# A change to a kernel

A Trainium2 kernel in raw Bass. Each change is traced through the code before it is run; then its result is given, and at the end why.

## The inputs

From the reference program:

~~~python
kernel_name = 'mk_lm_tower_d2_tok_ids256_r4_c89d5e'
~~~

The reference program's inputs, by name, type and shape:

~~~text
x: int32 [128, 128]
L0_tok_embed_table: float32 [25000, 150]
L0_tok_W1: float32 [75, 64]
L0_tok_b1: float32 [64]
L0_tok_W2: float32 [75, 64]
L0_tok_b2: float32 [64]
L0_tok_Wa: float32 [64, 1]
L0_tok_ba: float32 [1]
L0_attn_Wq: float32 [64, 64]
L0_attn_bq: float32 [64]
L0_attn_Wk: float32 [64, 64]
L0_attn_bk: float32 [64]
L0_attn_Wv: float32 [64, 64]
L0_attn_bv: float32 [64]
L0_attn_Wo: float32 [64, 64]
L0_attn_bo: float32 [64]
L0_ffn_ln1_w: float32 [64]
L0_ffn_ln2_w: float32 [64]
L0_ffn_wq: float32 [64, 64]
L0_ffn_wk: float32 [32, 64]
L0_ffn_wv: float32 [32, 64]
L0_ffn_wo: float32 [64, 64]
L0_ffn_router_w: float32 [8, 64]
L0_ffn_w1: float32 [8, 170, 64]
L0_ffn_w2: float32 [8, 64, 170]
L0_ffn_w3: float32 [8, 170, 64]
L1_attn_conv_w: float32 [64, 64, 5]
L1_attn_conv_b: float32 [64]
L1_attn_sqrt_beta: float32 [1, 1, 64]
L1_attn_ln_w: float32 [64]
L1_attn_ln_b: float32 [64]
L1_attn_q_w: float32 [64, 64]
L1_attn_q_b: float32 [64]
L1_attn_k_w: float32 [64, 64]
L1_attn_k_b: float32 [64]
L1_attn_v_w: float32 [64, 64]
L1_attn_v_b: float32 [64]
L1_attn_out_w: float32 [64, 64]
L1_attn_out_b: float32 [64]
L1_attn_gammas: float32 [8, 1, 1]
L1_ffn_attention_mask: float32 [8, 1, 1, 1024]
L1_ffn_wr: float32 [64, 1]
L1_ffn_br: float32 [1]
L1_ffn_w1: float32 [64, 256]
L1_ffn_b1: float32 [256]
L1_ffn_w2: float32 [256, 64]
L1_ffn_b2: float32 [64]
~~~

## The kernel

This version passes the check below. Parts that the changes do not touch are left out, as marked.

~~~python
from contextlib import ExitStack
import concourse.bass as bass
import numpy as np
from concourse import mybir
ALU = mybir.AluOpType
ACT = mybir.ActivationFunctionType
AX = mybir.AxisListType.X
F32 = mybir.dt.float32
BF16 = mybir.dt.bfloat16
I32 = mybir.dt.int32
P = 128
D = 64
GB = 4
W = GB * P
class Signals:
    def __init__(self, mem, phase, slots, **owned):
        self.slots, self.sems = slots, {}
        self.names = {engine: text.split() for engine, text in owned.items()}
        for listed in self.names.values():
            for name in listed:
                name, _, count = name.partition("*")
# ... lines 22 to 42 left out
class Mem:
    def __init__(self, nc, ctx):
        self.nc, self.ctx, self.sems = nc, ctx, []
    def sb(self, name, shape, dt=F32):
        return self.ctx.enter_context(self.nc.sbuf_tensor(name, shape, dt))
# ... lines 48 to 52 left out
    def clear_semaphores(self):
        numbers = sorted(s.num for s in self.sems)
        with self.nc.Block() as block:
            @block.gpsimd
            def _(pool):
# ... lines 58 to 63 left out
def phase_embed_attend(nc, dram, H, ident, gathered, NB):
# ... lines 65 to 68 left out
    SLOTS = 4
# ... lines 70 to 73 left out
    with ExitStack() as ctx:
# ... lines 75 to 77 left out
        nothing = m.sb("nothing", [P, 2], I32)
# ... lines 79 to 101 left out
        mx = [m.sb(f"mx{u}", [P, GB]) for u in range(SLOTS)]
# ... lines 103 to 116 left out
        S = Signals(m, "a", SLOTS,
                    gpsimd="idx_staged settled bias_added",
                    tensor="rows0_turned rows1_turned projected x_turned y_made v_made scored p_turned attended",
                    scalar="rows0_kept gate_exp0 gate_exp log_var rstd_made xT_kept v_kept p_exp pT_kept",
                    vector="rows1_kept gate_plus gated part0 part1 h0_made stats moments centred yT_kept "
                           "max_made shifted live_made live_row inv_sum inv_live att_made h_made")
# ... lines 123 to 137 left out
        with nc.Block() as block:
            @block.sync
            def _(sp):
# ... lines 141 to 152 left out
            def _(pool):
# ... lines 154 to 177 left out
            def _(pe):
# ... lines 179 to 257 left out
            def _(act):
# ... lines 259 to 314 left out
            def _(dve):
# ... lines 316 to 345 left out
                        nc.vector.tensor_reduce(mx[u7][:], grouped(b_s[:], P), AX, ALU.max).then_inc(S["max_made"], 1)
# ... lines 347 to 403 left out
def phase_block_attention(nc, dram, H, flatT, logits, ident, NB):
    NH, HD, NKV = 4, 16, 2
    NE = dram["router"].shape[1]
# ... lines 407 to 409 left out
    HALF = W // 2
    KEPT = 6
    PT = 8
    with ExitStack() as ctx:
        m_ = Mem(nc, ctx)
# ... lines 415 to 421 left out
        hide, ident_b = m_.sb("hide", [P, P], BF16), m_.sb("ident_b", [P, P], BF16)
# ... lines 423 to 434 left out
        mx = [m_.sb(f"b_mx{u}", [P, 2, GB]) for u in range(2)]
# ... lines 436 to 443 left out
        bS = m_.ps("b_S", [P, 2, 512])
        bT, bO = m_.ps("b_T", [P, 512]), m_.ps("b_O", [P, 512])
        XA, XB = m_.ps("b_XA", [P, 2, 512]), m_.ps("b_XB", [P, 2, 512])
        loaded, ready = m_.sem("b_loaded"), m_.sem("b_ready")
        U = {name: m_.sem(f"b_{name}") for name in
             ("scored", "max_made", "shifted", "exped", "turned", "pT_kept")}
# ... lines 450 to 471 left out
        with nc.Block() as block:
            @block.sync
            def _(sp):
# ... lines 475 to 481 left out
            def _(pool):
# ... lines 483 to 529 left out
            def _(pe):
                pe.wait_ge(ready, READY)
                def scores(K):
                    m, j = K // 2, K % 2
                    s = m % 2
                    if j == 0:
                        pe.wait_ge(G["q_kept"], m + 1)
                        pe.wait_ge(G["k_made"], m + 1)
                    if K >= 1:
                        pe.wait_ge(U["shifted"], K)
                    for e in range(2):
                        nc.tensor.matmul(bS[:, e, :], ident_b[:], hide[:, None, :].to_broadcast([P, GB, P]),
                                         start=True, stop=False)
                    for b in range(GB):
                        half, c = place(b)
                        c = slice(half * HALF + c.start, half * HALF + c.stop)
                        for e in range(2):
                            r = slice(STRIP * (2 * j + e), STRIP * (2 * j + e + 1))
                            last = nc.tensor.matmul(bS[:, e, cols(b)], q[s][r, c], k0[s][r, c], start=False,
                                                    stop=(b == GB - 1))
                    last.then_inc(U["scored"], 1)
# ... lines 551 to 560 left out
                def values(n):
# ... lines 562 to 564 left out
                    for b in range(GB):
                        half, _ = place(b)
# ... lines 567 to 589 left out
                for K in range(FIRST, LAST + 1):
# ... lines 591 to 593 left out
                    if j == 0:
# ... lines 595 to 604 left out
                        if there(m - 4):
                            pe.wait_ge(G["flT_kept"], m - 3)
                            after(pe, "yT_kept", m - 2)
                            for b in range(GB):
                                half, _ = place(b)
# ... lines 610 to 666 left out
            def _(act):
# ... lines 668 to 675 left out
                for K in range(FIRST, LAST + 1):
                    m, j = K // 2, K % 2
                    if j == 0:
# ... lines 679 to 686 left out
                        if there(n):
                            act.wait_ge(G["y_turned"], n + 1)
                            after(act, "out_made", n - 1)
                            nc.scalar.activation(yT[:], XB[:, 0, 0:HALF], ACT.Copy).then_inc(G["yT_kept"], 1)
# ... lines 691 to 698 left out
                    else:
                        n = m - 1
                        if there(n):
                            act.wait_ge(G["attended"], n + 1)
                            after(act, "back", n - 1)
                            nc.scalar.activation(attT[:], bO[:], ACT.Copy).then_inc(G["attT_kept"], 1)
                        n = m + 2
                        if there(n):
                            act.wait_ge(G["x_turned"], n + 1)
                            after(act, "v_made", n - 2)
                            nc.scalar.activation(xT[n % 2][:], XA[:, 0, 0:HALF], ACT.Copy).then_inc(G["xT_kept"], 1)
# ... lines 710 to 712 left out
                        if there(n):
# ... lines 714 to 716 left out
                            nc.scalar.activation(flT[:], XB[:, 0, :], ACT.Copy).then_inc(G["flT_kept"], 1)
# ... lines 718 to 727 left out
                    if 0 <= K < NQ:
                        act.wait_ge(U["shifted"], K + 1)
                        nc.scalar.activation(pr[K % 2][:], pr[K % 2][:], ACT.Exp).then_inc(U["exped"], 1)
                    if j == 0:
                        n = m + 3
                        if there(n):
# ... lines 734 to 739 left out
                            nc.scalar.activation(rstd[:], rstd[:], ACT.Exp, scale=-0.5).then_inc(G["rstd_made"], 1)
                        n = m - 3
                        if there(n):
# ... lines 743 to 746 left out
                            nc.scalar.activation(ss2[:], ss2[:], ACT.Exp, scale=-0.5).then_inc(G["rms2_made"], 1)
                    else:
# ... lines 749 to 754 left out
                        if there(n):
# ... lines 756 to 759 left out
                            nc.scalar.activation(rms[:], rms[:], ACT.Exp, scale=-0.5).then_inc(G["rms_made"], 1)
            @block.vector
            def _(dve):
# ... lines 763 to 766 left out
                nc.vector.tensor_copy(ident_b[:], ident[:]).then_inc(ready, 1)
# ... lines 768 to 774 left out
                def rope(n, dst, bank, table, made, kept):
                    dve.wait_ge(G[made], n + 1)
                    nc.vector.tensor_tensor(dst[:].rearrange("p (h i t) -> p h i t", h=2, t=P),
                                            halves(bank, HALF).rearrange("p h (i t) -> p h i t", t=P),
                                            table[:, None, None, :].to_broadcast([P, 2, 2, P]), ALU.mult)\
                        .then_inc(G[kept], 1)
                for K in range(FIRST, LAST + 1):
                    m, j = K // 2, K % 2
                    if j == 0:
# ... lines 784 to 794 left out
                        if there(n):
                            if n >= 2:
                                dve.wait_ge(U["scored"], 2 * (n - 1))
                            rope(n, q[n % 2], XB, rope_q, "q_made", "q_kept")
                    else:
                        n = m + 1
                        if there(n):
                            if n >= 2:
                                dve.wait_ge(U["scored"], 2 * (n - 1))
# ... lines 804 to 806 left out
                    if 0 <= K < NQ:
                        u = K % 2
                        dve.wait_ge(U["scored"], K + 1)
                        nc.vector.tensor_reduce(mx[u][:].rearrange("p e b -> p (e b)"),
                                                bS[:].rearrange("p e (b t) -> p (e b) t", t=P), AX, ALU.max)\
                            .then_inc(U["max_made"], 1)
                        dve.wait_ge(U["max_made"], K + 1)
                        if K >= 2:
                            dve.wait_ge(U["turned"], 2 * (K - 1))
                        nc.vector.tensor_tensor(pr[u][:].rearrange("p e (b t) -> p (e b) t", t=P),
                                                bS[:].rearrange("p e (b t) -> p (e b) t", t=P),
                                                over(mx[u][:].rearrange("p e b -> p (e b)"), P), ALU.subtract)\
                            .then_inc(U["shifted"], 1)
                    if j == 0:
                        n = m + 3
                        if there(n):
                            dve.wait_ge(G["squared"], n + 1)
                            after(dve, "msq_made", n - 1)
                            nc.vector.tensor_reduce(ss[:], sq[:], AX, ALU.add).then_inc(G["spread"], 1)
                        n = m - 3
                        if there(n):
                            dve.wait_ge(G["squared2"], n + 1)
                            after(dve, "flat_made", n - 1)
                            nc.vector.tensor_reduce(ss2[:], sq2[:], AX, ALU.add).then_inc(G["spread2"], 1)
# ... lines 831 to 853 left out
def phase_experts(nc, dram, H, flatT, logits, ident, NB):
    NE = dram["router"].shape[1]
# ... lines 856 to 858 left out
    SLOTS = 2
    PER = SLOTS * NCH
    with ExitStack() as ctx:
# ... lines 862 to 875 left out
        ex = m.sb("ex", [P, NB, NE])
        tie = m.sb("tie", [P, NB, NE])
        pick = m.sb("pick", [P, NB, NE])
        both = m.sb("both", [P, NB, NE])
# ... lines 880 to 895 left out
        shifted = m.sem("c_shifted")
        exped = m.sem("c_exped")
        route = m.sem("c_route")
        w_scaled, w_high, w_rest, w_mid = [m.sem(f"c_w_{name}") for name in ("scaled", "high", "rest", "mid")]
        parted = m.sem("c_parted")
        S = Signals(m, "c", SLOTS, tensor="h1_made h3_made wb_made summed", scalar="activated",
                    vector="multiplied weighted")
# ... lines 903 to 910 left out
        with nc.Block() as block:
            @block.sync
            def _(sp):
# ... lines 914 to 929 left out
            def _(pool):
# ... lines 931 to 933 left out
                for j, (w, (hh, mm, lh)) in enumerate(both_weights):
                    pool.wait_ge(w_high, j + 1)
                    pool.tensor_tensor(w[:], w[:], hh[:], ALU.subtract).then_inc(w_rest, 1)
                for j, (w, (hh, mm, lh)) in enumerate(both_weights):
                    pool.wait_ge(w_mid, j + 1)
                    pool.wait_ge(w_rest, j + 1)
                    pool.tensor_tensor(lh[0:D, :], w[0:D, :], mm[0:D, :], ALU.subtract).then_inc(ready, 1)
                pool.wait_ge(ready, READY)
                def prepare(n, s, k):
                    if k == 1:
                        pool.wait_ge(G["high_kept"], G.now(n))
                        pool.wait_ge(G["low_made"], G.before(n))
                        pool.tensor_tensor(x_rest[D:P, :], flatT[D:P, bass.ds(n * W, W)], x_hm[s][D:P, :],
                                           ALU.subtract).then_inc(G["rest_made"], 1)
# ... lines 948 to 953 left out
            def _(pe):
# ... lines 955 to 996 left out
            def _(act):
# ... lines 998 to 1001 left out
                for j, (w, (hh, mm, lh)) in enumerate(both_weights):
                    act.wait_ge(w_scaled, j + 1)
                    nc.scalar.activation(hh[:], w[:], ACT.Copy).then_inc(w_high, 1)
                for j, (w, (hh, mm, lh)) in enumerate(both_weights):
                    act.wait_ge(w_rest, j + 1)
                    nc.scalar.activation(mm[:], w[:], ACT.Copy).then_inc(w_mid, 1)
                    act.wait_ge(w_high, j + 1)
                    nc.scalar.activation(lh[D:P, :], hh[D:P, :], ACT.Copy).then_inc(ready, 1)
                act.wait_ge(shifted, 1)
                nc.scalar.activation(ex[:], ex[:], ACT.Exp).then_inc(exped, 1)
# ... lines 1012 to 1014 left out
                def prepare(n, s, k):
                    x = flatT[:, bass.ds(n * W, W)]
                    if k == 1:
                        if not isinstance(n, int) or n >= SLOTS:
                            act.wait_ge(S["wb_made"], S.now(n * NCH - NCH - 1))
                        nc.scalar.activation(x_hm[s][:], x, ACT.Copy).then_inc(G["high_kept"], 1)
# ... lines 1021 to 1023 left out
                    if k == 3:
                        act.wait_ge(G["rest_made"], G.now(n))
                        nc.scalar.activation(x_hm[s][D:P, :], x_rest[D:P, :], ACT.Copy).then_inc(G["mid_kept"], 1)
                    if k == 4:
                        act.wait_ge(G["w_turned"], G.past(n))
                        nc.scalar.activation(wnow[s][:], wts[:, bass.ds(n * GB, GB)].rearrange("p b k e -> p b (k e)"),
                                             ACT.Copy).then_inc(G["w_staged"], 1)
                    if k == 7:
                        act.wait_ge(G["w_turned"], G.now(n))
                        nc.scalar.activation(wT[s][:], bt[0:PARTS * NE, :], ACT.Copy).then_inc(G["wT_kept"], 1)
# ... lines 1034 to 1041 left out
            def _(dve):
# ... lines 1043 to 1056 left out
                nc.vector.tensor_tensor(ex[:], logits[:], over(top[:], NE), ALU.subtract).then_inc(shifted, 1)
# ... lines 1058 to 1068 left out
                dve.wait_ge(exped, 1)
                step(nc.vector.tensor_reduce(total[:], ex[:], AX, ALU.add))
                step(nc.vector.tensor_tensor(ex[:], ex[:], both[:], ALU.mult))
                step(nc.vector.tensor_reduce(top[:], ex[:], AX, ALU.add))
                step(nc.vector.scalar_tensor_tensor(top[:], total[:], 1e-9, top[:], ALU.mult, ALU.add))
                step(nc.vector.reciprocal(top[:], top[:]))
                step(nc.vector.tensor_tensor(ex[:], ex[:], over(top[:], NE), ALU.mult))
                for k in range(PARTS):
                    step(nc.vector.tensor_copy(low[:], ex[:]))
                    if k < PARTS - 1:
                        step(nc.vector.tensor_tensor(ex[:], ex[:], low[:], ALU.subtract))
# ... lines 1080 to 1105 left out
def phase_decay_attention(nc, dram, H, ident, NB):
    HD, NH = 8, 8
# ... lines 1108 to 1111 left out
    HALF = P // 2
    SEG = 3 * P
# ... lines 1114 to 1121 stand in the diff
        wv, wout = m_.sb("d_wv", [P, P]), m_.sb("d_wout", [P, P])
        conv, beta, keep = m_.sb("d_conv", [P, TAPS, P]), m_.sb("d_beta", [P, P]), m_.sb("d_keep", [P, P])
# ... lines 1124 to 1131 left out
        pos, posg = m_.sb("d_pos", [P, SEG]), m_.sb("d_posg", [P, NH, SEG])
        cont = m_.sb("d_cont", [P, 2 * SEG])
        hide_f, hide = m_.sb("d_hide_f", [P, SEG]), m_.sb("d_hide", [P, SEG], BF16)
        ident_b, fill = m_.sb("d_ident_b", [P, P], BF16), m_.sb("d_fill", [P, 512], BF16)
# ... lines 1136 to 1141 left out
        hT, hTr = m_.sb("d_hT", [P, 2 * P]), m_.sb("d_hTr", [P, SEG])
        qT = [m_.sb(f"d_qT{u}", [P, 2, 4 * P]) for u in range(2)]
        kT = [m_.sb(f"d_kT{u}", [P, 2, 2 * P]) for u in range(2)]
        v = [m_.sb(f"d_v{u}", [P, 6, NH, STRIP]) for u in range(KEEP_V)]
        mx, mx2 = [[m_.sb(f"d_{name}{u}", [P, 2, 2, 2]) for u in range(2)] for name in ("mx", "mx2")]
# ... lines 1147 to 1152 stand in the diff
        y, yT = [m_.sb(f"d_y{u}", [P, GB, D]) for u in range(2)], m_.sb("d_yT", [P, 2 * P])
        bS = [m_.ps(f"d_S{u}", [P, 2, 512]) for u in range(2)]
        bT, bO, X0, X1 = [m_.ps(f"d_{name}", [P, 512]) for name in ("T", "O", "X0", "X1")]
# ... lines 1156 to 1162 stand in the diff
             ("summed", "mean_made", "centred", "squared", "spread", "log_var", "rstd_made", "xn_made", "biased",
              "zb_made", "squared2", "spread2", "log_var2", "rstd2_made", "hn_made", "x_turned", "h_turned", "xT_kept",
# ... lines 1165 to 1171 left out
        def step_there(K):
            return 0 <= K < NQ
# ... lines 1174 to 1178 left out
        def long(tile):
            return tile[:, :, 0:2 * P].rearrange("p e (g t) -> p e g t", t=P)
        def short(tile):
            return tile[:, :, 2 * P:SEG].rearrange("p e (g t) -> p e g t", t=HALF)
        def wide(small, which, width):
            return small[:, which][:, :, :, None].to_broadcast([P, 2, 2, width])
        with nc.Block() as block:
            @block.sync
            def _(sp):
# ... lines 1188 to 1193 left out
            def _(pool):
                pool.wait_ge(ready, READY)
                for K in range(FIRST, LAST + 1):
# ... lines 1197 to 1213 stand in the diff
                            pool.wait_ge(G["hT_kept"], n + 1)
                            after(pool, "v_made", n - 1)
                            pool.tensor_copy(grouped(hTr[:, 0:2 * P], P), grouped(hT[:], P)[:, :, ::-1])
                            pool.tensor_copy(grouped(hTr[:, 2 * P:SEG], HALF), grouped(hT[:], P)[:, :, HALF - 1::-1])\
                                .then_inc(G["hTr_kept"], 1)
                        n = m + 3
                        if there(n):
# ... lines 1221 to 1224 left out
                            pool.tensor_tensor(hc[:], H[:, n * GB:(n + 1) * GB, :], over(mean[:], D), ALU.subtract)\
# ... lines 1226 to 1232 left out
                    if j == 2:
# ... lines 1234 to 1239 left out
                        if there(n):
                            pool.wait_ge(G["rstd_made"], n + 1)
# ... lines 1242 to 1255 stand in the diff
                nc.tensor.matmul(X0[0:3, :], lnb[:], wqk[:], start=True, stop=True)
                nc.tensor.matmul(X1[:, 0:1], wv[:], lnb[:, 0:1], start=True, stop=True).then_inc(folded, 1)
# ... lines 1258 to 1260 left out
                def scores(K):
                    m, j = K // PAIRS, K % PAIRS
                    u, s, c = K % 2, m % 2, j // 2
                    if j == 0:
# ... lines 1265 to 1271 stand in the diff
                        cols = slice(g * P, (g + 1) * P) if S else slice(2 * P + g * HALF, 2 * P + (g + 1) * HALF)
                        keys = slice(g * P + (0 if S else HALF), (g + 1) * P)
                        for e in range(2):
                            r = slice(STRIP * (j % 2 * 2 + e), STRIP * (j % 2 * 2 + e) + 2 * HD)
                            last = nc.tensor.matmul(bS[u][:, e, cols],
                                                    qT[s][r, c, (2 * g + S) * P:(2 * g + S + 1) * P],
                                                    kT[s][r, c, keys], start=False, stop=(g == 1 and S == 0))
                    last.then_inc(U["scored"], 1)
                def turn(K, e):
                    w = 2 * K + e
                    pe.wait_ge(U["exped2"], K + 1)
# ... lines 1283 to 1286 left out
                    for t in range(3):
                        last = nc.tensor.transpose(bT[:, t * P:(t + 1) * P], p2[K % KEEP_P][:, e, t * P:(t + 1) * P],
                                                   ident[:])
                    last.then_inc(U["turned"], 1)
                def values(i):
# ... lines 1292 to 1296 left out
                    vs = v[n % KEEP_V]
                    def weigh_values(g, S):
                        rows = slice(0, P) if S else slice(g * HALF, (g + 1) * HALF)
                        for side in range(2):
                            b = 2 * g + side
                            at = (g * P if S else 2 * P) + side * HALF
                            for e in range(QUAD):
                                last = nc.tensor.matmul(bO[e * STRIP:(e + 1) * STRIP,
                                                           b * P + S * HALF:b * P + (S + 1) * HALF],
                                                        vs[rows, b if S else GB + side, QUAD * c + e, :],
                                                        pT[(QUAD * i + e) % KEEP_T][rows, at:at + HALF],
                                                        start=True, stop=True)
                        return last
                    weigh_values(0, 0).then_inc(Q["near_done"], 1)
                    weigh_values(0, 1)
# ... lines 1312 to 1317 stand in the diff
                                                   tile[:, 2 * g:2 * g + 2, :].rearrange("p b d -> p (b d)"), ident[:])
                    last.then_inc(G[made], 1)
# ... lines 1320 to 1324 left out
                        last = nc.tensor.matmul(out, wqk[:, cols], rows, start=False, stop=(c == 1))
                    return last
# ... lines 1327 to 1340 stand in the diff
                            after(pe, "v_kept", m)
                            project(X0, 0, hT[:]).then_inc(G["q_made"], 1)
# ... lines 1343 to 1351 left out
                    if j == 2:
                        if there(m + 1):
# ... lines 1354 to 1358 left out
                            nc.tensor.matmul(X0[:, 2 * P:SEG], hTr[:, 2 * P:SEG], wv[:], start=True, stop=True).then_inc(G["v_made"], 1)
                    if K % 2 and quad_there(i):
# ... lines 1361 to 1366 stand in the diff
                        after(pe, "h_made", m - 3)
                        project(X1, 1, hTr[:, 0:2 * P]).then_inc(G["k_made"], 1)
# ... lines 1369 to 1388 left out
                    if K % 2 and quad_there(i):
                        pe.wait_ge(Q["attT_kept"], i + 1)
                        if step_there(K - 3):
                            pe.wait_ge(U["pT_kept"], 2 * (K - 2))
                        if i >= 1:
                            pe.wait_ge(Q["y_made"], i)
                        for b in range(GB):
# ... lines 1396 to 1401 stand in the diff
                act.wait_ge(loaded, 16 * LOADS)
                act.wait_ge(softened, 2)
                nc.scalar.activation(gab[:], gab[:], ACT.Exp, scale=-1.0).then_inc(softened, 1)
# ... lines 1405 to 1407 left out
                def keep_turned(K, e):
                    w = 2 * K + e
                    act.wait_ge(U["turned"], w + 1)
                    if w >= KEEP_T:
                        act.wait_ge(Q["attended"], (w - KEEP_T) // QUAD + 1)
                    nc.scalar.activation(pT[w % KEEP_T][:], bT[:, 0:SEG], ACT.Copy).then_inc(U["pT_kept"], 1)
                def reciprocal_deviation(out, spread, eps, n, log_done, made):
                    nc.scalar.activation(out[:], spread[:], ACT.Ln, scale=1.0 / D, bias=eps).then_inc(G[log_done], 1)
                    act.wait_ge(G[log_done], n + 1)
                    nc.scalar.activation(out[:], out[:], ACT.Exp, scale=-0.5).then_inc(G[made], 1)
# ... lines 1418 to 1442 stand in the diff
                            act.wait_ge(G["q_made"], n + 1)
                            if n >= 2:
                                act.wait_ge(U["scored"], PAIRS * (n - 1))
                            for side in range(2):
                                out = grouped(qT[n % 2][:].rearrange("p c x -> p (c x)"), P)
                                nc.scalar.activation(out[:, :, side * HALF:(side + 1) * HALF], grouped(X0[:], HALF),
                                                     ACT.Copy, scale=half[:, side:side + 1]).then_inc(G["q_kept"], 1)
# ... lines 1450 to 1454 left out
                    if K % 2 and quad_there(i):
                        act.wait_ge(Q["attended"], i + 1)
                        if i >= 1:
                            act.wait_ge(Q["back"], i)
# ... lines 1459 to 1464 stand in the diff
                            act.wait_ge(G["zb_made"], n + 1)
                            after(act, "spread2", n - 1)
                            nc.scalar.activation(sq2[:], zb[:], ACT.Square).then_inc(G["squared2"], 1)
                    if j == 1:
                        n = m + 1
                        if there(n):
                            act.wait_ge(G["k_made"], n + 1)
                            if n >= 2:
                                act.wait_ge(U["scored"], PAIRS * (n - 1))
                            nc.scalar.activation(kT[n % 2][:].rearrange("p c x -> p (c x)"), X1[:], ACT.Copy)\
# ... lines 1475 to 1485 left out
                    if j == 2:
                        n = m + 1
                        if there(n):
                            act.wait_ge(G["v_made"], n + 1)
                            if n >= KEEP_V:
                                act.wait_ge(Q["attended"], 2 * (n - KEEP_V + 1))
                            nc.scalar.activation(v[n % KEEP_V][:].rearrange("p b h e -> p (b h) e")[:, :, 0:HD],
                                                 grouped(X0[:, 0:SEG], HD), ACT.Copy).then_inc(G["v_kept"], 1)
                        n = m - 2
                        if there(n):
                            act.wait_ge(G["y_turned"], n + 1)
                            after(act, "out_made", n - 1)
                            nc.scalar.activation(yT[:], X1[:, 0:2 * P], ACT.Copy).then_inc(G["yT_kept"], 1)
                    if j == 3:
                        n = m + 3
                        if there(n):
# ... lines 1502 to 1505 left out
                            nc.scalar.activation(xT[:, :, PADT:], grouped(X0[:, 0:2 * P], P), ACT.Copy)\
                                .then_inc(G["xT_kept"], 1)
                        n = m + 2
                        if there(n):
                            act.wait_ge(G["h_turned"], n + 1)
# ... lines 1511 to 1516 stand in the diff
                steps = [0]
# ... lines 1518 to 1532 left out
                link(nc.vector.tensor_reduce(tapsum[:], taps, AX, ALU.add))
                nc.vector.scalar_tensor_tensor(taps, over(tapsum[:], D), -1.0 / D, taps, ALU.mult, ALU.add)\
                    .then_inc(ready, 1)
                link(nc.vector.tensor_reduce(biassum[:], convb[:], AX, ALU.add))
# ... lines 1537 to 1542 left out
                link(nc.vector.tensor_tensor(bqk_rest[:], bqk[:], bqk_h[:], ALU.subtract))
                link(nc.vector.tensor_copy(bqk_m[:], bqk_rest[:]))
                link(nc.vector.tensor_tensor(bqk_l[:], bqk_rest[:], bqk_m[:], ALU.subtract))
# ... lines 1546 to 1561 left out
                nc.vector.tensor_tensor(posg[:], pos[:, None, :].to_broadcast([P, NH, SEG]), over(gam[:], SEG), ALU.mult)\
                    .then_inc(ready, 1)
                nc.vector.tensor_copy(hide[:], hide_f[:]).then_inc(ready, 1)
                nc.vector.tensor_copy(ident_b[:], ident[:]).then_inc(ready, 1)
                nc.vector.memset(ones[:], 1.0).then_inc(ready, 1)
                nc.vector.memset(fill[:], 1.0).then_inc(ready, 1)
                for u in range(2):
                    nc.vector.memset(later[u][:, 0:1], 0.0).then_inc(chain, 1)
                for u in range(KEEP_V):
                    nc.vector.memset(v[u][:, :, :, HD:HD + 1], 1.0).then_inc(chain, 1)
                    nc.vector.memset(v[u][:, :, :, HD + 1:], 0.0).then_inc(chain, 1)
                steps[0] += 2 + 2 * KEEP_V
# ... lines 1574 to 1578 left out
                dve.wait_ge(ready, READY)
                for K in range(FIRST, LAST + 1):
# ... lines 1581 to 1598 stand in the diff
                        n, c = i // 2, i % 2
                        sums = bT[:].rearrange("p (b h e) -> p b h e", h=QUAD, e=STRIP)
# ... lines 1601 to 1609 left out
                    if j == 1:
                        n = m + 3
                        if there(n):
                            dve.wait_ge(G["squared"], n + 1)
                            after(dve, "log_var", n - 1)
                            nc.vector.tensor_reduce(ss[:], sq[:], AX, ALU.add).then_inc(G["spread"], 1)
                        n = m + 2
                        if there(n):
# ... lines 1618 to 1623 stand in the diff
                        if K >= 2:
                            dve.wait_ge(U["placed"], K - 1)
                        nc.vector.tensor_tensor_scan(later[u][:, 1:1 + 2 * SEG], cont[:],
                                                     ex[u][:].rearrange("p e s -> p (e s)"), 0.0, ALU.mult, ALU.add)\
                            .then_inc(U["scanned"], 1)
                        dve.wait_ge(U["scanned"], K + 1)
                        if K >= 2:
                            dve.wait_ge(U["scaled"], K - 1)
# ... lines 1632 to 1649 stand in the diff
                            dve.wait_ge(G["filtered"], n + 1)
                            after(dve, "hn_made", n - 1)
# ... lines 1652 to 1654 left out
                    if j == 3:
# ... lines 1656 to 1662 left out
                        if there(n):
                            after(dve, "centred", n - 1)
                            nc.vector.tensor_reduce(mean[:], H[:, n * GB:(n + 1) * GB, :], AX, ALU.add)\
                                .then_inc(G["summed"], 1)
        m_.clear_semaphores()
def phase_selected_mlp(nc, dram, out, H, ident, NB):
# ... lines 1669 to 1674 left out
    PAIRS = GB // 2
    AHEAD = 2
    with ExitStack() as ctx:
# ... lines 1678 to 1681 left out
        X = m.sb("g_X", [P, NB, D])
# ... lines 1683 to 1687 left out
        xT = [m.sb(f"g_xT{u}", [P, PAIRS * P]) for u in range(2)]
        hid = [m.sb(f"g_hid{u}", [P, NC, 2, PAIRS * P]) for u in range(2)]
# ... lines 1690 to 1700 left out
        scaled, weighted, residual = m.sem("g_scaled"), m.sem("g_weighted"), m.sem("g_residual")
        weighed, shifted = m.sem("g_weighed"), m.sem("g_shifted")
# ... lines 1703 to 1705 left out
        select, turned, turned_back, chosen = [m.sem(f"g_{name}") for name in
# ... lines 1707 to 1719 left out
        with nc.Block() as block:
            @block.sync
            def _(sp):
# ... lines 1723 to 1736 left out
            def _(pool):
                pool.wait_ge(loaded, 16 * LOADS)
                for n in range(NG):
                    if n * GB % FULL == 0:
                        pool.wait_ge(rstd_made, n * GB // FULL + 1)
                    pool.tensor_tensor(group(X, n), group(X, n), over(rstd[:, n * GB:(n + 1) * GB], D), ALU.mult)\
                        .then_inc(scaled, 1)
                    pool.wait_ge(scaled, n + 1)
                    if n >= 2:
                        pool.wait_ge(weighed, n - 1)
# ... lines 1747 to 1754 left out
            def _(pe):
                pe.wait_ge(loaded, 16 * LOADS)
                def turn(n):
                    pe.wait_ge(scaled, n + 1)
# ... lines 1759 to 1785 left out
                for n in range(NG):
                    if n == SELECT - 1:
                        pe.wait_ge(shifted, 1)
                        pe.wait_ge(xT_kept, n)
                        nc.tensor.transpose(bA[(n + 1) % 2][0:NB, 0:P], weight[:], ident[:]).then_inc(turned, 1)
# ... lines 1791 to 1804 left out
            def _(act):
                act.preload_act_table_set("natural_log_exp_and_others")
                for k in range(NF):
# ... lines 1808 to 1812 left out
                    if k >= 1:
# ... lines 1814 to 1818 left out
                        nc.scalar.activation(rstd[:, back], rstd[:, back], ACT.Exp, scale=-0.5).then_inc(rstd_made, 1)
# ... lines 1820 to 1824 left out
                nc.scalar.activation(rstd[:, back], rstd[:, back], ACT.Exp, scale=-0.5).then_inc(rstd_made, 1)
                act.preload_act_table_set("gelu_apprx_tanh_and_others")
                act.wait_ge(loaded, 16 * LOADS)
                def keep(n):
# ... lines 1829 to 1831 left out
                    nc.scalar.activation(xT[n % 2][:], bA[n % 2][:, 0:PAIRS * P], ACT.Copy).then_inc(xT_kept, 1)
# ... lines 1833 to 1843 left out
            def _(dve):
# ... lines 1845 to 1850 left out
                for k in range(NF):
                    cols = slice(k * FULL, (k + 1) * FULL)
                    nc.vector.tensor_reduce(sums[:, cols], full(H, k), AX, ALU.add).then_inc(summed, 1)
# ... lines 1854 to 1859 left out
                def weigh(n):
                    dve.wait_ge(weighted, n + 1)
                    nc.vector.tensor_reduce(weight[:, n * GB:(n + 1) * GB], xw[n % 2][:], AX, ALU.add)\
                        .then_inc(weighed, 1)
# ... lines 1864 to 1872 left out
                def choose(n):
                    nth = top8[:, (TOPK - 1) % 8:(TOPK - 1) % 8 + 1]
                    if n == REDUCED:
                        dve.wait_ge(weighed, NG)
                        nc.vector.tensor_scalar(weight[:], weight[:], br[:, 0:1], None, ALU.add).then_inc(shifted, 1)
                    if n == SELECT - 2:
                        dve.wait_ge(turned, 1)
# ... lines 1880 to 1918 left out
def tower(nc, dram, out, NB):
    NE = dram["router"].shape[1]
    with ExitStack() as ctx:
# ... lines 1922 to 1925 left out
        with nc.Block() as block:
            @block.sync
            def _(sp):
# ... lines 1929 to 1940 left out
def lay_out(inputs):
# ... lines 1942 to 1957 left out
    HD = 16
    turned = (np.arange(HD) + HD // 2) % HD
# ... lines 1960 to 1978 left out
    NE, HID = g["L0_ffn_w1"].shape[:2]
# ... lines 1980 to 1989 left out
        both = np.zeros((P, P), np.float32)
# ... lines 1991 to 1994 left out
        both = np.zeros((2, D, 2, 4, 4, 8), np.float32)
# ... lines 1996 to 2031 left out
def kernel(**inputs):
# ... lines 2033 to 2036 left out
    NB = laid["tokens"].shape[1]
# ... lines 2038 to 2045 left out
~~~

## The check

Each version is built for the chip and then run in the instruction-level simulator with its race detector on. The run must end, and the outputs must be finite and agree with the reference within bounds. A version can fail by a data race, a semaphore race, a deadlock, NaN or inf, wrong values, a read of memory that it has not written, or a refusal by the build. The simulator fills memory that was never written with NaN and refuses most reads of bytes that still belong to an earlier tile.

## Change 1, to the kernel above

~~~diff
--- before.py
+++ after.py
@@ -1114,8 +1114,8 @@
     NG = NB // GB
     PAIRS = NH // 2
     NQ = NG * PAIRS
-    KEEP_V, KEEP_P, KEEP_T = 3, 3, 8
-    WARM = 4
+    KEEP_V, KEEP_S, KEEP_P, KEEP_T = 3, 4, 3, 8
+    WARM = 3
     with ExitStack() as ctx:
         m_ = Mem(nc, ctx)
         wqk = m_.sb("d_wqk", [P, 4 * P])
@@ -1147,6 +1147,7 @@
         rtot = [m_.sb(f"d_rtot{u}", [P, 2, 2, 2]) for u in range(2)]
         ex, decay = [[m_.sb(f"d_{name}{u}", [P, 2, SEG]) for u in range(2)] for name in ("ex", "decay")]
         later = [m_.sb(f"d_later{u}", [P, 1 + 2 * SEG]) for u in range(2)]
+        kept = [m_.sb(f"d_kept{u}", [P, 2, SEG]) for u in range(KEEP_S)]
         p2 = [m_.sb(f"d_p2{u}", [P, 2, SEG]) for u in range(KEEP_P)]
         pT = [m_.sb(f"d_pT{u}", [P, SEG]) for u in range(KEEP_T)]
         attT, inv = m_.sb("d_attT", [P, W]), m_.sb("d_inv", [P, GB, QUAD])
@@ -1156,7 +1157,7 @@
         loaded, ready, chain = m_.sem("d_loaded"), m_.sem("d_ready"), m_.sem("d_chain")
         folded, softened, carried = m_.sem("d_folded"), m_.sem("d_softened"), m_.sem("d_carried")
         U = {name: m_.sem(f"d_{name}") for name in
-             ("scored", "max_made", "shifted", "exped", "scanned", "inv_total", "placed", "scaled", "log_done",
+             ("scored", "S_kept", "max_made", "shifted", "exped", "scanned", "inv_total", "placed", "scaled", "log_done",
               "root_done", "decay_made", "weighed", "max2_made", "shifted2", "exped2", "turned", "pT_kept")}
         Q = {name: m_.sem(f"dq_{name}") for name in ("near_done", "attended", "attT_kept", "back", "inv_sum", "y_made")}
         G = {name: m_.sem(f"dg_{name}") for name in
@@ -1197,17 +1198,17 @@
                     m, j = K // PAIRS, K % PAIRS
                     if step_there(K - 1):
                         u = (K - 1) % 2
+                        h = 2 * ((K - 1) % PAIRS)
+                        pool.wait_ge(U["scanned"], K)
+                        if K - 1 >= 2:
+                            pool.wait_ge(U["weighed"], K - 2)
+                        pool.tensor_tensor(decay[u][:], later[u][:, 0:2 * SEG].rearrange("p (e s) -> p e s", e=2),
+                                           posg[:, h:h + 2, :], ALU.mult).then_inc(U["placed"], 1)
                         pool.wait_ge(U["inv_total"], 2 * K)
                         pool.wait_ge(U["placed"], K)
                         pool.tensor_tensor(long(decay[u]), long(decay[u]), wide(rtot[u], 1, P), ALU.mult)
                         pool.tensor_tensor(short(decay[u]), short(decay[u]), wide(rtot[u], 0, HALF), ALU.mult)\
                             .then_inc(U["scaled"], 1)
-                    if step_there(K - 2):
-                        u, w = (K - 2) % 2, (K - 2) % KEEP_P
-                        pool.wait_ge(U["max2_made"], 2 * (K - 1))
-                        pool.tensor_tensor(long(p2[w]), long(p2[w]), wide(mx2[u], 1, P), ALU.subtract)
-                        pool.tensor_tensor(short(p2[w]), short(p2[w]), wide(mx2[u], 0, HALF), ALU.subtract)\
-                            .then_inc(U["shifted2"], 1)
                     if j == 0:
                         n = m + 1
                         if there(n):
@@ -1242,14 +1243,12 @@
                             after(pool, "x_turned", n - 1)
                             pool.wait_ge(G["centred"], n + 1)
                             pool.tensor_tensor(xn[:], hc[:], over(rstd[:], D), ALU.mult).then_inc(G["xn_made"], 1)
-                    if step_there(K):
-                        u = K % 2
-                        h = 2 * j
-                        pool.wait_ge(U["scanned"], K + 1)
-                        if K >= 2:
-                            pool.wait_ge(U["weighed"], K - 1)
-                        pool.tensor_tensor(decay[u][:], later[u][:, 0:2 * SEG].rearrange("p (e s) -> p e s", e=2),
-                                           posg[:, h:h + 2, :], ALU.mult).then_inc(U["placed"], 1)
+                    if step_there(K - 2):
+                        u, w = K % 2, (K - 2) % KEEP_P
+                        pool.wait_ge(U["max2_made"], 2 * (K - 1))
+                        pool.tensor_tensor(long(p2[w]), long(p2[w]), wide(mx2[u], 1, P), ALU.subtract)
+                        pool.tensor_tensor(short(p2[w]), short(p2[w]), wide(mx2[u], 0, HALF), ALU.subtract)\
+                            .then_inc(U["shifted2"], 1)
             @block.tensor
             def _(pe):
                 pe.wait_ge(loaded, 16 * LOADS)
@@ -1265,7 +1264,7 @@
                         pe.wait_ge(G["q_kept"], 2 * (m + 1))
                         pe.wait_ge(G["k_kept"], m + 1)
                     if K >= 2:
-                        pe.wait_ge(U["weighed"], K - 1)
+                        pe.wait_ge(U["S_kept"], K - 1)
                     for e in range(2):
                         nc.tensor.matmul(bS[u][:, e, 0:SEG], ident_b[:], hide[:], start=True, stop=False)
                     for g, S in ((0, 1), (1, 1), (0, 0), (1, 0)):
@@ -1312,6 +1311,9 @@
                     weigh_values(1, 1)
                     pe.wait_ge(Q["near_done"], i + 1)
                     weigh_values(1, 0).then_inc(Q["attended"], 1)
+                def keep_warm():
+                    for _ in range(WARM):
+                        nc.tensor.matmul(bO[:], ident_b[:], fill[:], start=True, stop=True)
                 def turn_pairs(bank, at, tile, made):
                     for g in range(2):
                         last = nc.tensor.transpose(bank[:, at + g * P:at + (g + 1) * P],
@@ -1327,14 +1329,15 @@
                 for K in range(FIRST, LAST + 1):
                     m, j = K // PAIRS, K % PAIRS
                     i = (K - 5) // 2
+                    if step_there(K + 1):
+                        scores(K + 1)
                     if step_there(K):
-                        scores(K)
                         if quad_there((K - 6) // 2):
                             pe.wait_ge(Q["attT_kept"], (K - 6) // 2 + 1)
-                        for _ in range(WARM):
-                            nc.tensor.matmul(bO[:], ident_b[:], fill[:], start=True, stop=True)
+                        keep_warm()
                     if step_there(K - 3):
                         turn(K - 3, 0)
+                        keep_warm()
                     if j == 0:
                         if there(m + 1):
                             pe.wait_ge(G["hT_kept"], m + 2)
@@ -1361,6 +1364,8 @@
                         values(i)
                     if step_there(K - 3):
                         turn(K - 3, 1)
+                        if K % 2 == 0:
+                            keep_warm()
                     if j == 1 and there(m + 1):
                         pe.wait_ge(G["hTr_kept"], m + 2)
                         after(pe, "zb_made", m + 2)
@@ -1396,6 +1401,7 @@
                             cols = slice(b * P, (b + 1) * P)
                             last = nc.tensor.transpose(bT[:, cols], attT[:, cols], ident[:])
                         last.then_inc(Q["back"], 1)
+                        keep_warm()
             @block.scalar
             def _(act):
                 act.preload_act_table_set("natural_log_exp_and_others")
@@ -1418,25 +1424,17 @@
                 for K in range(FIRST, LAST + 1):
                     m, j = K // PAIRS, K % PAIRS
                     i = (K - 5) // 2
+                    if step_there(K - 3):
+                        keep_turned(K - 3, 0)
+                    if step_there(K):
+                        act.wait_ge(U["shifted"], 2 * (K + 1))
+                        nc.scalar.activation(ex[K % 2][:], ex[K % 2][:], ACT.Exp).then_inc(U["exped"], 1)
                     if step_there(K - 1):
                         u = (K - 1) % 2
                         act.wait_ge(U["scaled"], K)
                         nc.scalar.activation(decay[u][:], decay[u][:], ACT.Ln, bias=1e-18).then_inc(U["log_done"], 1)
                         act.wait_ge(U["log_done"], K)
                         nc.scalar.activation(decay[u][:], decay[u][:], ACT.Exp, scale=0.5).then_inc(U["root_done"], 1)
-                    if step_there(K):
-                        act.wait_ge(U["shifted"], 2 * (K + 1))
-                        nc.scalar.activation(ex[K % 2][:], ex[K % 2][:], ACT.Exp).then_inc(U["exped"], 1)
-                    if step_there(K - 1):
-                        u = (K - 1) % 2
-                        act.wait_ge(U["root_done"], K)
-                        nc.scalar.activation(decay[u][:], decay[u][:], ACT.Exp, scale=-1.0).then_inc(U["decay_made"], 1)
-                    if step_there(K - 3):
-                        keep_turned(K - 3, 0)
-                    if step_there(K - 2):
-                        w = (K - 2) % KEEP_P
-                        act.wait_ge(U["shifted2"], K - 1)
-                        nc.scalar.activation(p2[w][:], p2[w][:], ACT.Exp).then_inc(U["exped2"], 1)
                     if j == 0:
                         n = m + 1
                         if there(n):
@@ -1459,6 +1457,16 @@
                         nc.scalar.activation(attT[:], bO[:], ACT.Copy).then_inc(Q["attT_kept"], 1)
                     if step_there(K - 3):
                         keep_turned(K - 3, 1)
+                    if step_there(K + 1):
+                        act.wait_ge(U["scored"], K + 2)
+                        if K + 1 >= KEEP_S:
+                            act.wait_ge(U["weighed"], K + 2 - KEEP_S)
+                        nc.scalar.activation(kept[(K + 1) % KEEP_S][:], bS[(K + 1) % 2][:, :, 0:SEG], ACT.Copy)\
+                            .then_inc(U["S_kept"], 1)
+                    if step_there(K - 1):
+                        u = (K - 1) % 2
+                        act.wait_ge(U["root_done"], K)
+                        nc.scalar.activation(decay[u][:], decay[u][:], ACT.Exp, scale=-1.0).then_inc(U["decay_made"], 1)
                     if j == 0:
                         n = m + 2
                         if there(n):
@@ -1511,6 +1519,10 @@
                             after(act, "q_made", n - 1)
                             after(act, "hTr_kept", n - 1)
                             nc.scalar.activation(hT[:], X0[:, 2 * P:4 * P], ACT.Copy).then_inc(G["hT_kept"], 1)
+                    if step_there(K - 2):
+                        w = (K - 2) % KEEP_P
+                        act.wait_ge(U["shifted2"], K - 1)
+                        nc.scalar.activation(p2[w][:], p2[w][:], ACT.Exp).then_inc(U["exped2"], 1)
             @block.vector
             def _(dve):
                 dve.wait_ge(loaded, 16 * LOADS)
@@ -1581,18 +1593,16 @@
                     m, j = K // PAIRS, K % PAIRS
                     if step_there(K):
                         u = K % 2
-                        dve.wait_ge(U["scored"], K + 1)
-                        if K >= 2:
-                            dve.wait_ge(U["exped"], K - 1)
-                        nc.vector.tensor_reduce(mx[u][:, 1], long(bS[u]), AX, ALU.max).then_inc(U["max_made"], 1)
-                        nc.vector.tensor_reduce(mx[u][:, 0], short(bS[u]), AX, ALU.max).then_inc(U["max_made"], 1)
+                        dve.wait_ge(U["S_kept"], K + 1)
+                        nc.vector.tensor_reduce(mx[u][:, 1], long(kept[K % KEEP_S]), AX, ALU.max).then_inc(U["max_made"], 1)
+                        nc.vector.tensor_reduce(mx[u][:, 0], short(kept[K % KEEP_S]), AX, ALU.max).then_inc(U["max_made"], 1)
                         dve.wait_ge(U["max_made"], 2 * K + 1)
                         if K >= 2:
                             dve.wait_ge(U["scanned"], K - 1)
-                        nc.vector.tensor_tensor(long(ex[u]), long(bS[u]), wide(mx[u], 1, P), ALU.subtract)\
+                        nc.vector.tensor_tensor(long(ex[u]), long(kept[K % KEEP_S]), wide(mx[u], 1, P), ALU.subtract)\
                             .then_inc(U["shifted"], 1)
                         dve.wait_ge(U["max_made"], 2 * K + 2)
-                        nc.vector.tensor_tensor(short(ex[u]), short(bS[u]), wide(mx[u], 0, HALF), ALU.subtract)\
+                        nc.vector.tensor_tensor(short(ex[u]), short(kept[K % KEEP_S]), wide(mx[u], 0, HALF), ALU.subtract)\
                             .then_inc(U["shifted"], 1)
                     i = (K - 6) // 2
                     if K % 2 == 0 and quad_there(i):
@@ -1618,6 +1628,18 @@
                             dve.wait_ge(G["squared2"], n + 1)
                             after(dve, "log_var2", n - 1)
                             nc.vector.tensor_reduce(ss2[:], sq2[:], AX, ALU.add).then_inc(G["spread2"], 1)
+                    if step_there(K - 2):
+                        u, w = K % 2, (K - 2) % KEEP_P
+                        dve.wait_ge(U["decay_made"], K - 1)
+                        if K - 2 >= KEEP_P:
+                            dve.wait_ge(U["turned"], 2 * (K - 1 - KEEP_P))
+                        nc.vector.scalar_tensor_tensor(p2[w][:], decay[u][:], 1e-5, kept[(K - 2) % KEEP_S][:],
+                                                       ALU.max, ALU.mult).then_inc(U["weighed"], 1)
+                        dve.wait_ge(U["weighed"], K - 1)
+                        if K - 2 >= 2:
+                            dve.wait_ge(U["shifted2"], K - 3)
+                        nc.vector.tensor_reduce(mx2[u][:, 1], long(p2[w]), AX, ALU.max).then_inc(U["max2_made"], 1)
+                        nc.vector.tensor_reduce(mx2[u][:, 0], short(p2[w]), AX, ALU.max).then_inc(U["max2_made"], 1)
                     if step_there(K):
                         u = K % 2
                         dve.wait_ge(U["exped"], K + 1)
@@ -1632,18 +1654,6 @@
                         sums = later[u][:, 1:1 + 2 * SEG].rearrange("p (e s) -> p e s", e=2)
                         nc.vector.reciprocal(rtot[u][:, 1], long(sums)[:, :, :, P - 1]).then_inc(U["inv_total"], 1)
                         nc.vector.reciprocal(rtot[u][:, 0], short(sums)[:, :, :, HALF - 1]).then_inc(U["inv_total"], 1)
-                    if step_there(K - 1):
-                        u, w = (K - 1) % 2, (K - 1) % KEEP_P
-                        dve.wait_ge(U["decay_made"], K)
-                        if K - 1 >= KEEP_P:
-                            dve.wait_ge(U["turned"], 2 * (K - KEEP_P))
-                        nc.vector.scalar_tensor_tensor(p2[w][:], decay[u][:], 1e-5, bS[u][:, :, 0:SEG],
-                                                       ALU.max, ALU.mult).then_inc(U["weighed"], 1)
-                        dve.wait_ge(U["weighed"], K)
-                        if K - 1 >= 2:
-                            dve.wait_ge(U["shifted2"], K - 2)
-                        nc.vector.tensor_reduce(mx2[u][:, 1], long(p2[w]), AX, ALU.max).then_inc(U["max2_made"], 1)
-                        nc.vector.tensor_reduce(mx2[u][:, 0], short(p2[w]), AX, ALU.max).then_inc(U["max2_made"], 1)
                     if j == 0:
                         n = m + 2
                         if there(n):
~~~

### Trace

1. The hunks, in order.
 - Constants: `KEEP_S = 4` is new, `WARM` goes from 4 to 3.
 - Four `kept` SBUF tiles `[P, 2, SEG]` fp32.
 - A semaphore `S_kept`.
 - Pool: the `placed` product moves from the end of trip K (tile K) to the start of trip K (tile K-1); the p2 shift for tile K-2 moves to the end.
 - PE `scores`: waits on `S_kept` instead of `weighed`.
 - PE: `keep_warm()` is defined, writing `bO`. `scores(K+1)` is issued at trip K, and warm bursts follow turn 0, turn 1 on even K, and `back`.
 - ACT: `keep_turned(K-3, 0)` comes first, then Exp of `ex`, then Ln and Exp of `decay`. The `bS` to `kept` copy of tile K+1 and the negative Exp follow turn 1; the p2 Exp comes last.
 - DVE: max and shift read `kept`, and the `exped` wait goes. The weighing and `mx2` handle tile K-2 before the scan, instead of K-1 after it.

2. `bS` and its only reader. PE writes tile t into `bS[t%2]` after `pe.wait_ge(U["S_kept"], K - 1)`, where K is t. Tile 5 waits for S_kept 4, so tile 3's copy has finished, and bank pair 1 is free. Tiles 0 and 1 need no wait. ACT reads `bS[(K+1)%2][:, :, 0:SEG]` after `scored >= K+2`, meaning tile K+1 is done. Every DVE read of `bS` in this phase's changed blocks is now a `kept` read, so no second reader is left for S_kept to miss. The copy covers columns 0..383 of both banks, all started by the `hide` matmul. ScalarE may read PSUM, and the output is fp32 in SBUF.

3. `kept` ring. At ACT trip K the tile is K+1 and the slot's last tile is K-3. The wait is `weighed >= K+2-4 = K-2`, and weighed K-2 means tile K-3 was read by the last DVE consumer. At K=3, tile 4 takes slot 0 after weighed 1 (tile 0). Does an earlier DVE reader escape? Max and shift of tile K-3 precede its weighing on the FIFO, and the weighing waits `decay_made`, which follows `exped` and `shifted`. Covered. Reads of tile K in `kept[K%4]` follow `S_kept >= K+1`, and tile K-2 is read later still.

4. Removed `exped >= K-1` wait on DVE. It guarded `mx[u]` and `ex[u]`. `ex[u]` is overwritten by the shift after `scanned >= K-1`, and scan K-2 itself waited `exped >= K-1`; both users are finished. `mx[u]` is overwritten by the reduce before that wait. Could shift K-2 still be reading it? DVE trip K-2 waited `exped >= K-1` before its scan, and that Exp waited `shifted >= 2(K-1)`. Both shifts of tile K-2 are therefore complete.

5. `decay` ring. Pool at trip K writes tile K-1 into slot (K-1)%2 after `weighed >= K-2`, meaning tile K-3. At K=5: slot 0, weighed 3, tile 2. Correct. `h = 2*((K-1)%PAIRS)` matches the old `2*j` of that tile. It then waits `inv_total >= 2K` and `placed >= K`, and scales. ACT waits `scaled >= K`, `log_done >= K`, `root_done >= K`. DVE reads tile K-2 with `decay_made >= K-1`, in slot K%2 = (K-2)%2. Counts agree.

6. `later` and `rtot`. Scan K waits `placed >= K-1` (Pool has read tile K-2). The reciprocals of tile K-2 also read `later[u]`. They are proven done because the weighing placed before the scan waits `decay_made >= K-1`, which follows scaled and so inv_total of tile K-2. `rtot[u]` is rewritten after `scaled >= K-1`. Closed.

7. `p2` and `mx2`. Slot (K-2)%3 was last used by tile K-5; the wait is `turned >= 2(K-4)`, both turns of K-5. First instance K=5: tile 3, turned 2, tile 0. `mx2[u]` waits `shifted2 >= K-3`, tile K-4. Pool waits `max2_made >= 2(K-1)`, two per tile through K-2. ACT waits `shifted2 >= K-1`; PE `turn(K-3)` waits `exped2 >= K-2`, tile K-3, issued at ACT trip K-1. All match. The weighing has two fp32 SBUF inputs `decay` and `kept`, both from partition 0, legal for VectorE.

8. Scores one trip early: are q and k ready? At K=-1 (m=-1, j=3) `scores(0)` wants q_kept 2 and k_kept 1. ACT makes these at j=0 and j=1 of m=-1, trips -4 and -3. In the middle, `scores(8)` at K=7 needs q_kept 6 and k_kept 3, given at trips 4 and 5. Overwriting `qT[n%2]` at trip 4m, n=m+1, waits `scored >= 4m`, all tiles of group m-1; correct. The last call is K=NQ-2, tile NQ-1. FIRST is not printed, but groups handled with n=m+3 from 0 need it well below -1.

9. `bO` and the warm bursts. Values land in `bO` at odd K; ACT copies them to `attT` after `attended`. On that trip the burst after turn 1 is skipped, since it needs `K % 2 == 0`. The next burst is after `back`, behind `pe.wait_ge(Q["attT_kept"], i + 1)`. At K=7, i=1: bursts before the values follow attT_kept 1, awaited at K=5; the values come; the final burst follows attT_kept 2. In the tail at K=NQ+1 and NQ+2 `step_there(K)` is false and the first wait is absent, but the odd-trip wait still precedes any burst. Matmuls start and complete in program order (the Trainium skill, TensorE page). A question remains about row tiles: a burst uses all rows and `weigh_values(0, 0)` half of them in the same bank. The rows overlap, so they are not the disjoint row tiles that may write together; the disjoint pair 0:64 and 64:128 stays separated by `near_done`.

10. Deadlock, one trip K.
 - PE: `scores(K+1)` needs S_kept K (ACT trip K-2); turn 0 needs exped2 K-2 (ACT K-1).
 - ACT: turn 0 copy needs PE K; Exp needs shifted from DVE K's head, which needs S_kept K+1 (ACT K-1); scaled K needs Pool K's head, fed by DVE K-1 (scan and weighed K-2). The S copy needs scored K+2, first on PE K, and weighed K-2 from DVE K-1. The last Exp needs Pool K's tail, fed by DVE K's weighing.
 - DVE: the weighing needs decay_made K-1 (ACT K-1), turned from PE K-2 and shifted2 from Pool K-2. The scan needs exped K+1, early on ACT K.
 At K even, turn 0 may need `y_made` from DVE K; that block lies before the scan and before any ACT K result, so the ACT head is not in a ring. Some turn waits (1283 to 1286) are left out, but they are unchanged.

11. Pool's tail now stands behind the j blocks such as `rstd_made`. ACT's p2 Exp also stands after its own j blocks, so a Pool wait on ACT's same trip is served before ACT waits on Pool's tail. Does PE's `back` close? It needs `pT_kept >= 2(K-2)`, given by ACT's second turned copy before the S copy. Yes.

12. X0 reuse: was q_kept ordered through the old `weighed` wait? At PE trip 4m+2, before the v projection, `scores(4m+3)` waits S_kept 4m+2. ACT gives that in trip 4m, after its q copies. The order is kept even without the left-out waits.

13. Resources. `kept` adds 4*2*384*4 = 12288 bytes per partition. The printed large tiles of this phase come to about 120 KB; H and some tiles are left out, so no total forms. PSUM is unchanged at 8 banks. One more semaphore is small against the 256 on the core, of which some are reserved.

14. Weighing: no fault is found. The riskiest new access is ACT overwriting `kept[(K+1)%4]`, closed by `act.wait_ge(U["weighed"], K + 2 - KEEP_S)`. The next riskiest is the burst into `bO`, closed by the attT_kept wait and the even-K condition. The remaining doubt is in left-out waits and the SBUF total. The forecast is a pass.

Verdict before the run: it passes the check (chance of passing: 87 in 100).

### Result

The version passed the check. It also gave the right result on a Trainium2 chip.

## Why change 1 passed

A near version failed with a data race:

~~~text
PsumBankConflict: PSUM bank conflict (core 0): Activation READ(d_S0) and the earlier DVE READ(d_S0) both use PSUM bank 0, partitions 0-31, and nothing orders them: the earlier instruction is DVE instruction #2198 and engine Activation is only synchronized with DVE instructions through #2195.
Prior Instruction I-26602 : DVE TensorReduce out=[dt.float32@d_mx0_set:[[8, 128], [1, 4]]] in=[dt.float32@d_S0_set+256:[[1024, 128], [512, 2], [64, 2], [1, 64]]] op=AluOpType.max axis=AxisListType.X  update:S[d_max_made]++1
[cut]
~~~

From that version to this one (the hunks that bear on the fault; 4 others are left out):

~~~diff
--- before.py
+++ after.py
@@ -1425,10 +1425,4 @@
                     m, j = K // PAIRS, K % PAIRS
                     i = (K - 5) // 2
-                    if step_there(K):
-                        act.wait_ge(U["scored"], K + 1)
-                        if K >= KEEP_S:
-                            act.wait_ge(U["weighed"], K - KEEP_S + 1)
-                        nc.scalar.activation(kept[K % KEEP_S][:], bS[K % 2][:, :, 0:SEG], ACT.Copy)\
-                            .then_inc(U["S_kept"], 1)
                     if step_there(K - 3):
                         keep_turned(K - 3, 0)
@@ -1464,4 +1458,10 @@
                     if step_there(K - 3):
                         keep_turned(K - 3, 1)
+                    if step_there(K + 1):
+                        act.wait_ge(U["scored"], K + 2)
+                        if K + 1 >= KEEP_S:
+                            act.wait_ge(U["weighed"], K + 2 - KEEP_S)
+                        nc.scalar.activation(kept[(K + 1) % KEEP_S][:], bS[(K + 1) % 2][:, :, 0:SEG], ACT.Copy)\
+                            .then_inc(U["S_kept"], 1)
                     if step_there(K - 1):
                         u = (K - 1) % 2
@@ -1594,14 +1594,14 @@
                     if step_there(K):
                         u = K % 2
-                        dve.wait_ge(U["scored"], K + 1)
-                        nc.vector.tensor_reduce(mx[u][:, 1], long(bS[u]), AX, ALU.max).then_inc(U["max_made"], 1)
-                        nc.vector.tensor_reduce(mx[u][:, 0], short(bS[u]), AX, ALU.max).then_inc(U["max_made"], 1)
+                        dve.wait_ge(U["S_kept"], K + 1)
+                        nc.vector.tensor_reduce(mx[u][:, 1], long(kept[K % KEEP_S]), AX, ALU.max).then_inc(U["max_made"], 1)
+                        nc.vector.tensor_reduce(mx[u][:, 0], short(kept[K % KEEP_S]), AX, ALU.max).then_inc(U["max_made"], 1)
                         dve.wait_ge(U["max_made"], 2 * K + 1)
                         if K >= 2:
                             dve.wait_ge(U["scanned"], K - 1)
-                        nc.vector.tensor_tensor(long(ex[u]), long(bS[u]), wide(mx[u], 1, P), ALU.subtract)\
+                        nc.vector.tensor_tensor(long(ex[u]), long(kept[K % KEEP_S]), wide(mx[u], 1, P), ALU.subtract)\
                             .then_inc(U["shifted"], 1)
                         dve.wait_ge(U["max_made"], 2 * K + 2)
-                        nc.vector.tensor_tensor(short(ex[u]), short(bS[u]), wide(mx[u], 0, HALF), ALU.subtract)\
+                        nc.vector.tensor_tensor(short(ex[u]), short(kept[K % KEEP_S]), wide(mx[u], 0, HALF), ALU.subtract)\
                             .then_inc(U["shifted"], 1)
                     i = (K - 6) // 2
~~~

The easiest place to break is PSUM `bS`, because both ScalarE and VectorE need the scores. In this version only the copy into `kept[(K + 1) % KEEP_S]` reads `bS`, after `act.wait_ge(U["scored"], K + 2)`. VectorE starts behind `dve.wait_ge(U["S_kept"], K + 1)` and takes max and shift from `kept[K % KEEP_S]`. PE rewrites the bank after `pe.wait_ge(U["S_kept"], K - 1)`, so that one count covers every reader.

The near version let both engines go on the same condition, `scored` at `K + 1`: ACT copied `bS[K % 2]` while DVE reduced `long(bS[u])` and `short(bS[u])`. Its message names an Activation READ of `d_S0` against DVE #2198, a max reduce into `d_mx0`. The offset 256 and run of 64 match `short`. Activation was synchronized with DVE only through #2195.

The deciding rule comes from the message and from the Trainium skill's PSUM page: two different engines may not access one bank and 32-partition quadrant at once, reads against reads included. The near version's `scores` is not printed, but a wait there holds back only PE and does not order the two readers.

The trace in hindsight. The forecast was right. Step 2 decided it by showing that no DVE read of `bS` remains. It argued only from bank reuse, however, and never named the read-against-read conflict. Step 14 ranked the `kept` ring as the riskiest access; the near run broke on `bS`.

Step 12 is false where it says "The order is kept even without the left-out waits". At m = -1 the trip is K = -2 and `step_there(-1)` is false, so no `scores` call orders group 0; that case rests on left-out lines.

Step 8 guesses at `FIRST`, step 10 leaves some turn waits unseen, and step 13 forms no total. The pass settles the build's space and the absence of deadlock for this run.

To carry over. When a change adds a second engine's copy out of a PSUM bank, check that every other engine reading that bank is ordered against the copy or moved to the SBUF copy behind its semaphore; a shared wait on the producer does not order two readers.
